# A change to a kernel

A Trainium2 kernel in raw Bass. Each change is traced through the code before it is run; then its result is given, and at the end why.

## The inputs

From the reference program:

~~~python
kernel_name = 'mk_flamingo_gated_d2_seqx_r4_d0dbe0'
~~~

The reference program's inputs, by name, type and shape:

~~~text
x: float32 [4, 512, 512]
ctx_512: float32 [4, 512, 128]
g_xattn: float32 [2]
g_ffn: float32 [2]
L0_ffn_w_gate: float32 [512, 8]
L0_ffn_w_gate_up: float32 [8, 512, 512]
L0_ffn_w_down: float32 [8, 256, 512]
L0_ffn_w_sh_gate_up: float32 [512, 2048]
L0_ffn_w_sh_down: float32 [1024, 512]
L1_ffn_gate_w: float32 [512, 32]
L1_ffn_wg: float32 [32, 512, 192]
L1_ffn_wu: float32 [32, 512, 192]
L1_ffn_wd: float32 [32, 192, 512]
L1_ffn_sg: float32 [512, 384]
L1_ffn_su: float32 [512, 384]
L1_ffn_sd: float32 [384, 512]
~~~

## The kernel

This version passes the check below. Parts that the changes do not touch are left out, as marked.

~~~python
from contextlib import ExitStack
import concourse.bass as bass
from concourse import mybir
ALU = mybir.AluOpType
ACT = mybir.ActivationFunctionType
AX = mybir.AxisListType
F32 = mybir.dt.float32
F32R = mybir.dt.float32r
I32 = mybir.dt.int32
P = 128
B, S, H = 4, 512, 512
TOK = B * S
TT = TOK // P
TPB = S // P
QH, KVH = 32, 8
D = H // QH
G = QH // KVH
KVD = KVH * D
EPS = 1e-5
UNITS = B * KVH
RING = 8
LAG_MAX, LAG_NEG, LAG_EXP, LAG_OUT = 1, 2, 3, 4
SLOTS = TPB * G
PAIR = 2 * D
PLACES = 7
AHEAD = 4
TURN_NEG_AT, TURN_Q_AT, TURN_OUT_AT, SCALE_AT = 2, 5, 6, 14
COPY_OUT_AT, COPY_NEG_AT, COPY_Q_AT = 1, 3, 6
def ring_order(k):
    order = []
    for d in range(SLOTS // 2):
        order += [("max", 2 * d), ("max", 2 * d + 1)]
        order += [("neg", 0)] * (d == TURN_NEG_AT) + [("q", 0)] * (d == TURN_Q_AT and k % 2) + [("out", 0)] * (d == TURN_OUT_AT)
    return [(k, *entry) for entry in order]
RING_ORDER = [entry for k in range(KVH) for entry in ring_order(k)]
RING_BANK = {entry: i % 3 for i, entry in enumerate(RING_ORDER)}
RING_BANK[RING_ORDER[-1]] = 1
def make_attention(nc, layer, t):
    x = t["x"]
    with ExitStack() as ctx:
        def sb(name, shape, dt=F32):
            return ctx.enter_context(nc.sbuf_tensor(f"{name}_{layer}", shape, dt))
        def sem(name):
            return t["sem"]("attn_" + name)
        score_ps = ctx.enter_context(nc.psum_tensor(f"score_ps_{layer}", [P, 2, 2, S], F32))
        ring_ps = ctx.enter_context(nc.psum_tensor(f"ring_ps_{layer}", [P, 3, S], F32))
        out_ps = ctx.enter_context(nc.psum_tensor(f"out_ps_{layer}", [P, S], F32))
# ... lines 48 to 80 left out
        def steps(eng, step):
            for k in range(KVH):
                step(0, k)
            with eng.Fori(1, B) as b:
                for k in range(KVH):
                    step(b, k)
            for k in range(LAG_OUT):
                step(B, k)
        def stage(b, k, lag):
            if isinstance(b, int) and not 0 <= b * KVH + k - lag < UNITS:
                return None
            return b * KVH + (k - lag)
        def batch_head(b, k, lag):
            return b + (k - lag) // KVH, (k - lag) % KVH
        def past(b, k, n):
            return not isinstance(b, int) or b * KVH + k >= n
        def turn_of(b, k):
            if k % 2 == 0 or (isinstance(b, int) and b == B):
                return None
            return b * (KVH // 2) + (k + 3) // 2
        def max_place(b, k, i):
            lag, n = LAG_MAX - (i + AHEAD) // SLOTS, (i + AHEAD) % SLOTS
            return lag, n, stage(b, k, lag)
        def ring(k, what, i=0):
            return ring_ps[:, RING_BANK[k, what, i], :]
# ... lines 106 to 108 left out
            def load_x(b):
                sp.dma_start(x[:, b * TPB:(b + 1) * TPB, :],
                             t["x_rows"][b * S:(b + 1) * S, :].rearrange("(n p) d -> p n d", p=P)).then_inc(x_loaded[b], 16)
# ... lines 112 to 140 left out
            def place_max(b, k):
                if (u := stage(b, k, LAG_NEG)) is None:
                    return
                par, slot = (k - LAG_NEG) % 2, (k - LAG_NEG) % RING
                sp.wait_ge(max_copied, u + 1)
                for part in range(2):
                    sp.dma_start(q_turned[3 + 4 * part:P:64, slot, :, :].bitcast(F32),
                                 max_rows[part * G:(part + 1) * G, par, :].bitcast(F32)).then_inc(max_placed[par], 16)
            def step(b, k):
                place(b, k)
                place_max(b, k)
# ... lines 152 to 154 left out
        def _(pool):
# ... lines 156 to 162 left out
            def root(b, n=0):
                tiles = slice(b * TPB, (b + 1) * TPB)
                pool.wait_ge(ln_var, n + b + 1)
                pool.tensor_tensor(out=rstd[:, tiles], in0=mean_var[:, tiles, 1], in1=minus_half[:, tiles], op=ALU.pow
                                   ).then_inc(ln_rstd, 1)
            def put_v(b, k):
                if (u := stage(b, k, LAG_MAX)) is None:
                    return
                bb, g = batch_head(b, k, LAG_MAX)
                if past(b, k, LAG_MAX + RING):
                    pool.wait_ge(pv_done, TPB * u + (TPB - TPB * RING))
                    pool.nop(nofuse=True)
                pool.tensor_copy(v_ones[:, (k - LAG_MAX) % RING, :, 0:D], ctx_tok[:, bass.ds(bb * TPB, TPB), g * D:(g + 1) * D]
                                 ).then_inc(v_ready, 1)
# ... lines 177 to 189 left out
            def split_q(b, k):
# ... lines 191 to 198 left out
                pool.nop(nofuse=True)
                pool.tensor_copy(q_hi[:, half, pair, :], q_raw[:, pair, :]).then_inc(q_hi_made, 1)
                pool.wait_ge(q_hi_made, turn + 1)
                pool.nop(nofuse=True)
                pool.tensor_tensor(out=q_lo[:, half, pair, :], in0=q_raw[:, pair, :], in1=q_hi[:, half, pair, :].bitcast(F32),
                                   op=ALU.subtract).then_inc(q_split, 1)
            def add_x(b, k):
                if (u := stage(b, k, LAG_OUT)) is None:
                    return
                bb, g = batch_head(b, k, LAG_OUT)
                xu = x[:, bass.ds(bb * TPB, TPB), g * (G * D):(g + 1) * (G * D)]
                pool.wait_ge(out_read, u + 1)
                pool.nop(nofuse=True)
                pool.tensor_tensor(out=xu, in0=xu, in1=scaled[:].rearrange("p (c h) d -> p c (h d)", c=TPB), op=ALU.add
                                   ).then_inc(x_added, 1)
# ... lines 214 to 219 left out
            def step(b, k):
                if isinstance(b, int) and b == 0 and 0 < k < B:
                    root(k)
                split_max(b, k)
                if isinstance(b, int) and b == 0 and k == LAG_MAX:
                    pool.wait_ge(v_gated, 1)
                put_v(b, k)
                split_q(b, k)
                add_x(b, k)
                if isinstance(b, int) and b == B and k >= 1:
                    root(k - 1, B)
            steps(pool, step)
        @block.tensor
        def _(pe):
# ... lines 234 to 255 left out
            def turn_q(b, k):
                if (turn := turn_of(b, k)) is None:
                    return
                pe.wait_ge(ln_done, b * TPB + (TPB if k < 4 else 2 * TPB))
                ring_bank_free(b, k, "q")
                first, pair = (4 if k < 4 else 0), (k + 3) // 2 % 2
                for c in range(TPB):
                    mm = pe.transpose(ring(k, "q")[:, c * P:(c + 1) * P],
                                      xh[:, c, pair, first:first + 4, :].rearrange("p u e -> p (u e)"), ident[:])
                mm.then_inc(q_turns, 1)
            def turn_max(b, k):
                if (u := stage(b, k, LAG_NEG)) is None:
                    return
                pe.wait_ge(max_split, u + 1)
                ring_bank_free(b, k, "neg")
                for c in range(TPB):
                    mm = pe.transpose(ring(k, "neg")[0:2 * G, c * P:(c + 1) * P].bitcast(F32R),
                                      max_parts[:, (k - LAG_NEG) % 2, c, :], ident_r[:])
                mm.then_inc(max_turned, 1)
            def turn_out(b, k):
                if (u := stage(b, k, LAG_OUT)) is None:
                    return
                pe.wait_ge(out_copied, u + 1)
                ring_bank_free(b, k, "out")
                for c in range(TPB):
                    mm = pe.transpose(ring(k, "out")[:, c * P:(c + 1) * P], out_rows[:, c * P:(c + 1) * P], ident[:])
                mm.then_inc(out_turned, 1)
            def head_rows(a):
                return slice(64 * a, 64 * a + 64)
            def score_for_max(b, k, i):
# ... lines 286 to 290 left out
                if n == 0:
                    pe.wait_ge(placed[par], 16 * PLACES * ((u + 2 - par) // 2) if isinstance(u, int) else
                               b * (16 * PLACES * KVH // 2) + 16 * PLACES * ((k - lag) // 2 + 1))
                ring_bank_free(b, k, "max", i)
                rows = head_rows(h % 2)
                pe.matmul(ring(k, "max", i), q_turned[rows, slot, h // 2, c * P:(c + 1) * P],
                          k_turned[rows, slot, :], start=True, stop=True).then_inc(max_scored, 1)
            def score_for_exp(b, k, c, pair, a):
                lag, c = (LAG_EXP, c) if c < TPB else (LAG_EXP - 1, 0)
                if (u := stage(b, k, lag)) is None:
# ... lines 301 to 303 left out
                if n == 0 and a == 1:
                    pe.wait_ge(max_placed[par], 16 * u + (32 if par == 0 else 16))
                if a == 1 and (past(b, k, lag + 1) or n >= 2):
                    pe.wait_ge(exped, 2 * TPB * u + (n - 1))
# ... lines 308 to 312 left out
            def probs_times_v(b, k, c):
                if (u := stage(b, k, LAG_EXP)) is None:
                    return
                if c == 0:
                    pe.wait_ge(v_ready, u + 1)
                    if past(b, k, LAG_EXP + 1):
                        pe.wait_ge(out_copied, u + 0)
                pe.wait_ge(exped, 2 * TPB * u + 2 * c + 2)
                for h in range(G):
                    mm = pe.matmul(out_ps[32 * h:32 * h + 32, :], v_ones[:, (k - LAG_EXP) % RING, c, :],
                                   probs[:, c % 2, h // 2, h % 2, :], start=(c == 0), stop=(c == TPB - 1))
                mm.then_inc(pv_done, 1)
# ... lines 325 to 343 left out
        def _(act):
# ... lines 345 to 349 left out
            def copy_q(b, k):
                if (turn := turn_of(b, k)) is None:
                    return
                act.wait_ge(q_turns, turn + 1)
                if past(b, k, 1):
                    act.wait_ge(q_split, turn + (-1))
                act.activation(q_raw[:, (k + 3) // 2 % 2, :], ring(k, "q"), ACT.Copy).then_inc(q_copied, 1)
            def copy_max(b, k):
                if (u := stage(b, k, LAG_NEG)) is None:
                    return
                par = (k - LAG_NEG) % 2
                act.wait_ge(max_turned, u + 1)
                if past(b, k, LAG_NEG + 2):
                    act.wait_ge(max_placed[par], 16 * u + (0 if par == 0 else -16))
                act.activation(max_rows[:, par, :], ring(k, "neg")[0:2 * G, :], ACT.Copy).then_inc(max_copied, 1)
            def exp(b, k, c, pair):
                if (u := stage(b, k, LAG_EXP)) is None:
                    return
                act.wait_ge(scored, 2 * TPB * u + 2 * c + pair + 1)
                if past(b, k, LAG_EXP + 1) or c >= 2:
                    act.wait_ge(pv_done, TPB * u + (c - 1))
                act.activation(probs[:, c % 2, pair, :, :], score_ps[:, pair, :, :], ACT.Exp,
                               scale=float(D) ** -0.5).then_inc(exped, 1)
            def copy_out(b, k):
                if (u := stage(b, k, LAG_OUT)) is None:
                    return
                act.wait_ge(pv_done, TPB * u + TPB)
                if past(b, k, LAG_OUT + 1):
                    act.wait_ge(out_turned, u + 0)
                act.activation(out_rows[:], out_ps[:], ACT.Copy).then_inc(out_copied, 1)
            def step(b, k):
                for n in range(2 * TPB):
                    exp(b, k, n // 2, n % 2)
                    if n == COPY_OUT_AT:
                        copy_out(b, k)
                    if n == COPY_NEG_AT:
                        copy_max(b, k)
                    if n == COPY_Q_AT:
                        copy_q(b, k)
# ... lines 389 to 392 left out
        def _(dve):
            def moments(b, n=0):
                tiles = range(b * TPB, (b + 1) * TPB)
                for i in tiles:
                    dve.bn_stats(stats[:, i, :], x[:, i, :]).then_inc(ln_stats, 1)
                dve.wait_ge(ln_stats, 2 * TPB * (n + b) + TPB)
                for i in tiles:
                    dve.bn_aggr(mean_var[:, i, :], stats[:, i, :]).then_inc(ln_stats, 1)
                dve.wait_ge(ln_stats, 2 * TPB * (n + b) + 2 * TPB)
                var = mean_var[:, b * TPB:(b + 1) * TPB, 1]
                dve.tensor_scalar(var, var, EPS, None, ALU.add).then_inc(ln_var, 1)
            def normalize(b, c):
                tile = slice(b * TPB + c, b * TPB + c + 1) if isinstance(b, int) else bass.ds(b * TPB + c, 1)
                dve.tensor_scalar(xh[:, c, :, :, :].rearrange("p a u e -> p u a e"),
                                  x[:, tile, :].rearrange("p t (u a e) -> p (t u) a e", u=KVH, a=2),
                                  mean_var[:, tile, 0:1].rearrange("p a o -> p (a o)"), rstd[:, tile],
                                  ALU.subtract, ALU.mult).then_inc(ln_done, 1)
            def next_batch(b, n):
                c, rest = divmod(n, 4)
                if rest:
                    return
                if c == 0:
                    dve.wait_ge(ln_rstd, B)
                    dve.wait_ge(q_turns, b * (KVH // 2) + KVH // 2)
                normalize(b + 1 if isinstance(b, int) else (b + 1) % B, c)
            def split_k(b):
                dve.wait_ge(k_hi_made, b + 1)
                cols = slice(b * S, (b + 1) * S)
                dve.tensor_tensor(k_lo[:, :, cols], ctx_T[:, :, cols], k_hi[:, :, cols].bitcast(F32), ALU.subtract
                                  ).then_inc(k_lo_made, 1)
# ... lines 423 to 428 left out
            def take_max(b, k, i):
                lag, n, u = max_place(b, k, i)
                if u is None:
                    return
                par, c, h = (k - lag) % 2, n // G, n % G
                if n == 0 and past(b, k, lag + 2):
                    dve.wait_ge(max_split, u + (-1))
                dve.wait_ge(max_scored, SLOTS * u + n + 1)
                col = 2 * (h % 2) + h // 2
                dve.tensor_reduce(maxima[:, par, c, col:col + 1], ring(k, "max", i), AX.X, ALU.max).then_inc(max_taken, 1)
            def scale_out(b, k):
                if (u := stage(b, k, LAG_OUT)) is None:
                    return
                turned_out = ring(k, "out").rearrange("p (c h e) -> p (c h) e", c=TPB, h=G)
                dve.wait_ge(out_turned, u + 1)
                dve.reciprocal(recip[:], turned_out[:, :, D]).then_inc(recip_ready, 1)
                dve.wait_ge(recip_ready, u + 1)
                if past(b, k, LAG_OUT + 1):
                    dve.wait_ge(x_added, u + 0)
                dve.tensor_tensor(scaled[:], turned_out[:, :, 0:D],
                                  recip[:, :, None].to_broadcast([P, SLOTS, D]), ALU.mult).then_inc(out_read, 1)
            def step(b, k):
                if isinstance(b, int) and b == 0 and 0 < k < B:
                    dve.wait_ge(x_loaded[k], 16)
                    moments(k)
                    split_k(k)
                if isinstance(b, int) and b == B and k >= 1:
                    dve.wait_ge(x_added, KVH * k)
                    moments(k - 1, B)
                for n in range(SLOTS):
                    take_max(b, k, n)
                    if n == SCALE_AT:
                        scale_out(b, k)
                    if k == KVH // 2:
                        next_batch(b, n)
            steps(dve, step)
            dve.wait_ge(x_added, UNITS)
SCHED = P + 8
PRODUCTS = ((0, 0), (0, 1), (1, 0))
SOFT_SEMS = ("gathered_a", "gathered_b", "accumulated_a", "accumulated_b")
def make_ffn(nc, layer, t):
    x, gate = t["x"], t["gates"][:, 1:2]
    E, F, FS, K = t["E"], t["F"], t["FS"], t["K"]
    HC = H // P
    FC = FS // P
    FK = 2
    FW = F // FK
    NBK = 2
    ROWS = TOK + P
    PAIRS = TT * K
    HOTS = min(4, 2 * HC * F // 512)
    EVERY = max(2, 6 * HC * FC * (B - 1) // PAIRS // 2)
    TABLE_BANK = 4
    with ExitStack() as ctx:
        def sb(name, shape, dt=F32):
            return ctx.enter_context(nc.sbuf_tensor(f"{name}_f{layer}", shape, dt))
        def sem(name):
            return t["sem"]("ffn_" + name)
        def soft_sem(name):
            return t["soft_sems"][layer][name]
        def dram(name, shape, dt=F32):
            return nc.dram_tensor(f"{name}_f{layer}", shape, dt, kind="Internal").ap()
        bank = ctx.enter_context(nc.psum_tensor(f"bank_f{layer}", [P, 8, 512], F32))
        xh_rows = dram("xh_rows", (ROWS, H))
        acc_rows = t["out"] if layer == 1 else dram("acc_rows", (ROWS, H))
        sched_dram = dram("sched_dram", (P, 3), I32)
        stats, mean_var, rstd, minus_half = t["stats"], t["mean_var"], t["rstd"], t["minus_half"]
        with ExitStack() as first_use:
            xh = first_use.enter_context(nc.sbuf_tensor(f"xh_f{layer}", [P, 2, TPB, H], F32))
        x_parts = sb("x_parts", [P, 2, HC, S], F32R)
        w_router = sb("w_router", [P, HC, E])
        logits_T = sb("logits_T", [E, S])
        logits = sb("logits", [P, TT, E])
        with ExitStack() as first_use:
            first_use.enter_context(nc.sbuf_tensor(f"w_gu_even_f{layer}", [P, HC, 2 * F], F32))
            slot_hot = first_use.enter_context(nc.sbuf_tensor(f"slot_hot_f{layer}", [P, HOTS, P], F32R))
            tile_hot = first_use.enter_context(nc.sbuf_tensor(f"tile_hot_f{layer}", [P, HOTS, 3, P], F32R))
        w_gu = sb("w_gu", [P, 2, HC, 2 * F])
        w_dn = sb("w_dn", [FW, 2, FK, H])
        zero_tile = sb("zero_tile", [P, H])
# ... lines 509 to 524 left out
        ones_e, before, before_n = sb("ones_e", [P, E]), sb("before", [P, E]), sb("before_n", [P, E])
# ... lines 526 to 531 left out
        with ExitStack() as first_use:
            def sb_first(name, shape):
                return first_use.enter_context(nc.sbuf_tensor(f"{name}_f{layer}", shape, F32))
            w_sh_gate, w_sh_up = sb_first("w_sh_gate", [P, HC, FS]), sb_first("w_sh_up", [P, HC, FS])
            w_sh_down = sb_first("w_sh_down", [P, FC, H])
            xT = sb_first("xT", [P, HC, TOK])
            silu_T, h_T = sb_first("silu_T", [P, NBK, S]), sb_first("h_T", [P, FC, S])
            w_sh_parts = first_use.enter_context(nc.sbuf_tensor(f"w_sh_parts_f{layer}", [P, 2, 2, HC, P], F32R))
        w_gu_parts = sb("w_gu_parts", [P, 2, 2, HC, 2 * F], F32R)
        w_dn_parts = sb("w_dn_parts", [FW, 2, 2, FK, H], F32R)
        xg_T = sb("xg_T", [P, 2, 2, HC, P], F32R)
        silu_g, h_tok, hg_T = sb("silu_g", [P, 2, F]), sb("h_tok", [P, 2, F]), sb("hg_T", [FW, 2, 2, FK, P], F32R)
        ln_stats, ln_var, ln_rstd, ln_done = sem("ln_stats"), sem("ln_var"), sem("ln_rstd"), sem("ln_done")
# ... lines 545 to 554 left out
        table_ready = sem("table_ready")
        gu_done, silu_done, h_done, y_done, y_read = (sem(n) for n in ("gu_done", "silu_done", "h_done", "y_done", "y_read"))
        acc_set, expert_w = sem("acc_set"), sem("expert_w")
        in_cols, gathered, xg_turned, xg_copied = sem("in_cols"), [soft_sem("gathered_a"), soft_sem("gathered_b")], sem("xg_turned"), sem("xg_copied")
# ... lines 559 to 566 left out
        def y0(c):
            return (y_tok if c < 2 else xg)[:, c % 2, :]
        ZEROED, CONSTS = 13, 21
        block = ctx.enter_context(nc.Block())
        @block.sync
        def _(sp):
# ... lines 573 to 584 left out
            def load_expert(e, half):
                sp.dma_start(w_gu[:, half, :, 0:F], t["wg"](e).rearrange("a (c p) f -> p (a c) f", p=P)).then_inc(expert_w, 16)
                sp.dma_start(w_gu[:, half, :, F:2 * F], t["wu"](e).rearrange("a (c p) f -> p (a c) f", p=P)).then_inc(expert_w, 16)
                sp.dma_start(w_dn[:, half, :, :], t["wd"](e).rearrange("a (c p) h -> p (a c) h", p=FW)).then_inc(expert_w, 16)
# ... lines 589 to 600 left out
            sp.wait_ge(expert_w, 48)
            sp.wait_ge(hot_used, PAIRS)
            load_expert(1, 1)
            with sp.Fori(1, E // 2) as pair:
# ... lines 605 to 619 left out
        def _(pool):
# ... lines 621 to 653 left out
            def slot_one_hot(n):
                k, i = n // TT, n % TT
                if n >= HOTS:
                    pool.wait_ge(hot_used, n - HOTS + 1)
                pool.tensor_scalar(slot_hot[:, n % HOTS, :], count_f[:], slot_of[:, i, k:k + 1], None, ALU.is_equal
                                   ).then_inc(slot_hot_made, 1)
            def add_y0(c):
                pool.wait_ge(y_read, c + 1)
                pool.tensor_tensor(out=x[:, c, :], in0=x[:, c, :], in1=y0(c), op=ALU.add).then_inc(y0_added, 1)
# ... lines 663 to 673 left out
            def gather(i, half):
                pool.wait_ge(in_cols, i + 1)
                pool.nop(nofuse=True)
                pool.indirect_dma_start(xg[:, half, :], None, xh_rows,
                                        bass.IndirectOffsetOnAxis(ap=idx_in[:, half:half + 1], axis=0)
                                        ).then_inc(gathered[half], 16)
            def others_landed(i):
                return pool.value_load(sched[0:1, bass.ds(i, 1), 2:3].rearrange("a i c -> a (i c)"),
                                       min_val=16, max_val=16 * (P // 2))
            def scatter(i, half, others):
                pool.wait_ge(out_cols, i + 1)
                pool.wait_ge(ey_copied, i + 1)
                if others is not None:
                    pool.wait_ge(accumulated[1 - half], others)
                    pool.nop(nofuse=True)
                pool.indirect_dma_start(acc_rows, bass.IndirectOffsetOnAxis(ap=idx_out[:, half:half + 1], axis=0),
                                        y_tok[:, half, :], None, compute_op=ALU.add).then_inc(accumulated[half], 16)
            def step(i, half, others=None):
                if others is None:
                    others = others_landed(i - 2)
                pool.wait_ge(xg_turned, i + 3)
                gather(i + 4, half)
                scatter(i - 2, half, others)
# ... lines 697 to 715 left out
        def _(pe):
            ident = t["ident"]
            def turn_batch(b):
                for c in range(TPB):
                    pe.wait_ge(ln_done, TPB * b + c + 1)
                    if not isinstance(b, int) or TPB * b + c >= 2:
                        pe.wait_ge(xt_copied, TPB * b + (c - 1))
                    for d in range(HC):
                        mm = pe.transpose(bank[:, c % 2, d * P:(d + 1) * P],
                                          xh[:, b % 2, c, d * P:(d + 1) * P], ident[:])
                    mm.then_inc(xt_turned, 1)
            def logits_batch(b):
                pe.wait_ge(router_in, 16)
                pe.wait_ge(xt_copied, TPB * b + TPB)
                if not isinstance(b, int) or b >= 1:
                    pe.wait_ge(lT_copied, b + 0)
                for d in range(HC):
                    mm = pe.matmul(bank[0:E, 2, :], w_router[:, d, :], xT[:, d, bass.ds(b * S, S)],
                                   start=(d == 0), stop=(d == HC - 1))
                mm.then_inc(lT_done, 1)
            def turn_logits(b):
                pe.wait_ge(lT_copied, b + 1)
                if not isinstance(b, int) or b >= 1:
                    pe.wait_ge(logits_in, b + 0)
                pe.nop(nofuse=True)
                for c in range(TPB):
                    mm = pe.transpose(bank[:, 3, c * E:(c + 1) * E], logits_T[:, c * P:(c + 1) * P], ident[0:E, 0:E])
                mm.then_inc(l_turned, 1)
# ... lines 744 to 755 left out
            def rank():
                pe.wait_ge(mask_ready, 1)
                pe.wait_ge(const_set, CONSTS)
                for o, m in ((6, tri), (7, ones_m)):
                    mm = pe.matmul(bank[:, o, 0:TT * E], m[:], mask[:].rearrange("p t e -> p (t e)"), start=True, stop=True)
                mm.then_inc(ranked, 1)
            def table_sum(n):
                pe.wait_ge(slot_hot_made, n + 1)
                pe.wait_ge(tile_hot_made, n + 1)
                mm = pe.matmul(bank[:, TABLE_BANK, 0:3 * P], slot_hot[:, n % HOTS, :],
                               tile_hot[:, n % HOTS, :, :].rearrange("p c t -> p (c t)"),
                               start=(n == 0), stop=(n == PAIRS - 1))
                mm.then_inc(hot_used, 1)
            def shared_gu(g, f):
                n = g * FC + f
                if n >= NBK:
                    pe.wait_ge(h_done, n + (1 - NBK))
                for w, o in ((w_sh_gate, 0), (w_sh_up, 1)):
                    if g > 0:
                        pe.wait_ge(sx_split, g)
                        pe.wait_ge(sw_split, (n - FC) * 2 + o + 1)
                    for d in range(HC):
                        if g == 0:
                            mm = pe.matmul(bank[:, 2 * (n % NBK) + o, :], w[:, d, f * P:(f + 1) * P],
                                           xT[:, d, 0:S], start=(d == 0), stop=(d == HC - 1))
                            continue
                        for j, (w_part, x_part) in enumerate(PRODUCTS):
                            mm = pe.matmul(bank[:, 2 * (n % NBK) + o, :], w_sh_parts[:, o, w_part, d, :],
                                           x_parts[:, x_part, d, :], start=(d == 0 and j == 0),
                                           stop=(d == HC - 1 and j == 2))
                            done = (((n - FC) * 2 + o) * HC + d) * 3 + j
                            if d == HC - 1 and j == 2 and o == 0:
                                mm.then_inc(gate_done, 1)
                            elif d == HC - 1 and j == 2:
                                mm.then_inc(gu_done, 1)
                            if (done + 1) % EVERY == 0 and done // EVERY < PAIRS:
                                table_sum(done // EVERY)
                    if g == 0:
                        mm.then_inc(gate_done if o == 0 else gu_done, 1)
            def shared_group(g):
                for f in range(FC):
                    shared_gu(g, f)
                    if g == 0 and f == 0:
                        rank()
                pe.wait_ge(h_done, g * FC + FC)
                if g == 0:
                    pe.wait_ge(ranks_read, 2)
                for c in range(TPB):
                    if g > 0 or c >= 2:
                        pe.wait_ge(y_read, TPB * g + (c - 1))
                    for f in range(FC):
                        mm = pe.matmul(bank[:, 6 + c % 2, :], h_T[:, f, c * P:(c + 1) * P], w_sh_down[:, f, :],
                                       start=(f == 0), stop=(f == FC - 1))
                    mm.then_inc(y_done, 1)
            for g in range(B):
                shared_group(g)
            pe.wait_ge(y_read, TT)
            def turn_x(i, half):
                if isinstance(i, int):
                    pe.wait_ge(gathered[half], 16 * (i // 2 + 1))
                else:
                    pe.wait_ge(gathered[half], 8 * i + (16 if half == 0 else 8))
                if not isinstance(i, int) or i >= 1:
                    pe.wait_ge(xg_copied, i + 0)
                for d in range(HC):
                    mm = pe.transpose(bank[:, 6, d * P:(d + 1) * P], xg[:, half, d * P:(d + 1) * P], ident[:])
                mm.then_inc(xg_turned, 1)
            def gate_up(i, half, e):
                pe.wait_ge(gu_split, 2 * e + 2)
                pe.wait_ge(xg_copied, i + 1)
                if not isinstance(i, int) or i >= 2:
                    pe.wait_ge(eh_done, i + (-1))
                n, par = 0, pe.snap(e % 2)
                for d in range(HC):
                    for x_part, w_part in PRODUCTS:
                        mm = pe.matmul(bank[:, half, 0:2 * F], xg_T[:, half, x_part, d, :],
                                       w_gu_parts[:, bass.ds(par, 1), w_part, d, :].rearrange("p a f -> p (a f)"),
                                       start=(n == 0), stop=(n == 3 * HC - 1))
                        n += 1
                mm.then_inc(egu_done, 1)
            def turn_h(i, half):
                pe.wait_ge(eh_done, i + 1)
                if not isinstance(i, int) or i >= 1:
                    pe.wait_ge(eh_copied, i + 0)
                for f in range(FK):
                    mm = pe.transpose(bank[0:FW, 7, f * P:(f + 1) * P], h_tok[:, half, f * FW:(f + 1) * FW], ident[:])
                mm.then_inc(eh_turned, 1)
            def down(i, half, e, before=None):
                pe.wait_ge(eh_copied, i + 1)
                if before is not None:
                    pe.wait_ge(ey_copied, before)
                elif not isinstance(i, int) or i >= 2:
                    pe.wait_ge(ey_copied, i + (-1))
                pe.wait_ge(dn_split, e + 1)
# ... lines 850 to 857 left out
            def expert_of(i):
                return pe.value_load(sched[0:1, bass.ds(i, 1), 0:1].rearrange("a i c -> a (i c)"), min_val=0, max_val=E - 1)
            def last_tiles(n):
                return pe.value_load(turns_i[0:1, n:n + 1], min_val=6, max_val=127)
            def step(i, half):
                e_down, e_next = expert_of(i - 2), expert_of(i + 1)
                turn_h(i - 1, 1 - half)
                turn_x(i + 2, half)
                down(i - 2, half, e_down)
                gate_up(i + 1, 1 - half, e_next)
            pe.wait_ge(sched_in, 16)
# ... lines 869 to 878 left out
            turn_pairs = pe.value_load(turns_i[0:1, 3:4], min_val=1, max_val=31)
            with pe.Fori(0, turn_pairs) as pair:
                for i in range(3, 7):
                    step(pair * 4 + i, i % 2)
            left_over = pe.value_load(turns_i[0:1, 4:5], min_val=0, max_val=1)
            left_from = pe.value_load(turns_i[0:1, 5:6], min_val=4, max_val=124)
# ... lines 885 to 891 left out
        def _(act):
            def copy_batch(b):
                for c in range(TPB):
                    act.wait_ge(xt_turned, TPB * b + c + 1)
                    act.activation(xT[:, :, bass.ds(b * S + c * P, P)], bank[:, c % 2, :].rearrange("p (d m) -> p d m", d=HC),
                                   ACT.Copy).then_inc(xt_copied, 1)
            def copy_logits_T(b):
                act.wait_ge(lT_done, b + 1)
                if b >= 1:
                    act.wait_ge(l_turned, b)
                act.activation(logits_T[:], bank[0:E, 2, :], ACT.Copy).then_inc(lT_copied, 1)
            def copy_logits(b):
                act.wait_ge(l_turned, b + 1)
                act.activation(logits[:, b * TPB:(b + 1) * TPB, :].rearrange("p t e -> p (t e)"),
                               bank[:, 3, 0:TPB * E], ACT.Copy).then_inc(logits_in, 1)
# ... lines 907 to 922 left out
            def shared_x_hi(g):
                act.wait_ge(gu_done, g * FC)
                act.activation(x_parts[:, 0, :, :], xT[:, :, g * S:(g + 1) * S], ACT.Copy).then_inc(sx_hi, 1)
            def shared_w_hi(n):
                f = n % FC
                for o, w in ((0, w_sh_gate), (1, w_sh_up)):
                    act.wait_ge(gate_done if o == 0 else gu_done, n)
                    act.activation(w_sh_parts[:, o, 0, :, :], w[:, :, f * P:(f + 1) * P], ACT.Copy).then_inc(sw_hi, 1)
            def shared_silu(g, f):
                n = g * FC + f
                act.wait_ge(gu_done, n + 1)
                if n >= NBK:
                    act.wait_ge(h_done, n + (1 - NBK))
                if g == 0:
                    act.activation(h_T[:, f, :], bank[:, 2 * (n % NBK) + 1, :], ACT.Copy)
                act.activation(silu_T[:, n % NBK, :], bank[:, 2 * (n % NBK), :], ACT.Silu).then_inc(silu_done, 1)
# ... lines 939 to 944 left out
            for c in range(TPB):
                act.wait_ge(y_done, c + 1)
                act.activation(y0(c), bank[:, 6 + c % 2, :], ACT.Copy, scale=gate[:, 0:1]).then_inc(y_read, 1)
            for n in range(FC, B * FC):
# ... lines 949 to 955 left out
            def split_of(i):
                return act.value_load(sched[0:1, bass.ds(i, 1), 1:2].rearrange("a i c -> a (i c)"), min_val=0, max_val=E - 1)
            def gu_hi(e, piece):
                act.wait_ge(expert_w, 48 * e + 48)
                par = e % 2 if isinstance(e, int) else act.snap(e % 2)
                rows = slice(piece * HC // 2, (piece + 1) * HC // 2)
                act.activation(w_gu_parts[:, bass.ds(par, 1), 0, rows, :].rearrange("p a d f -> p (a d f)"),
                               w_gu[:, bass.ds(par, 1), rows, :].rearrange("p a d f -> p (a d f)"), ACT.Copy
                               ).then_inc(gu_hi_done, 1)
            def dn_hi(e):
                par = e % 2 if isinstance(e, int) else act.snap(e % 2)
                act.activation(w_dn_parts[:, bass.ds(par, 1), 0, :, :].rearrange("p a f h -> p (a f h)"),
                               w_dn[:, bass.ds(par, 1), :, :].rearrange("p a f h -> p (a f h)"), ACT.Copy).then_inc(dn_hi_done, 1)
            def x_hi(i, half):
                act.wait_ge(xg_turned, i + 1)
                if not isinstance(i, int) or i >= 2:
                    act.wait_ge(egu_done, i + (-1))
                act.activation(xg_T[:, half, 0, :, :].rearrange("p d m -> p (d m)"), bank[:, 6, :], ACT.Copy).then_inc(xg_hi, 1)
            def h_hi(i, half, before=None):
                act.wait_ge(eh_turned, i + 1)
                if before is not None:
                    act.wait_ge(ey_done, before)
                elif not isinstance(i, int) or i >= 2:
                    act.wait_ge(ey_done, i + (-1))
                act.activation(hg_T[:, half, 0, :, :].rearrange("p f m -> p (f m)"), bank[0:FW, 7, 0:FK * P], ACT.Copy
                               ).then_inc(eh_hi, 1)
            def silu(i, half):
                act.wait_ge(egu_done, i + 1)
                if not isinstance(i, int) or i >= 2:
                    act.wait_ge(eh_done, i + (-1))
                act.activation(silu_g[:, half, :], bank[:, half, 0:F], ACT.Silu).then_inc(esilu_done, 1)
            def y_out(i, half, before=None):
                act.wait_ge(ey_done, i + 1)
                if before is not None:
                    act.wait_ge(accumulated[half], 8 * before)
                elif not isinstance(i, int) or i >= 2:
                    act.wait_ge(accumulated[half], 8 * i + (-8 * half))
                row, weight = (table_sb[:, bass.ds(i, 1), c:c + 1].rearrange("p a c -> p (a c)") for c in range(2))
                act.activation(idx_out[:, half:half + 1], row, ACT.Copy).then_inc(out_cols, 1)
                act.activation(y_tok[:, half, :], bank[:, 2 + half, :], ACT.Copy, scale=weight).then_inc(ey_copied, 1)
            def step(i, half):
# ... lines 997 to 1006 left out
                with act.If(late != 0):
                    dn_hi(late)
            act.wait_ge(y_done, TT)
            gu_hi(0, 0)
            gu_hi(0, 1)
# ... lines 1012 to 1036 left out
        def _(dve):
# ... lines 1038 to 1054 left out
            def then(ins, signal=None, value=None):
                if signal is not None:
                    ins.then_inc(signal, 1)
                    dve.wait_ge(signal, value)
                    return
                count[0] += 1
                ins.then_inc(chain, 1)
                dve.wait_ge(chain, count[0])
            def over_e(a):
                return a[:, :, None].to_broadcast([P, TT, E])
# ... lines 1065 to 1104 left out
            then(dve.tensor_scalar(cnt_i[:], cnt_i[:], P.bit_length() - 1, None, ALU.logical_shift_right))
            then(dve.tensor_scalar(tiles_f[:], cnt_i[:], 1.0, None, ALU.max))
            then(dve.tensor_tensor_scan(ends_f[:], ones_e[:], tiles_f[:], 0.0, ALU.mult, ALU.add))
            then(dve.tensor_tensor(expert_base[:], ends_f[:], tiles_f[:], ALU.subtract))
# ... lines 1109 to 1111 left out
            for i in range(TT):
                ins = dve.max(top_rows[:, i, :], row1[:, i, :])
            then(ins)
            then(dve.tensor_scalar(code_i[:], top_rows[:, :, 0:K], -1.0, None, ALU.add))
# ... lines 1116 to 1135 left out
            then(dve.tensor_tensor(sched_f[:, 1:2], next_e[:], has_next[:], ALU.mult))
            then(dve.tensor_scalar(sched_f[:, 0:1], ncol[:, 0:1], float(E - 1), None, ALU.min))
            then(dve.tensor_scalar(turns_i[:, 0:1], ends_i[:, E - 1:E], 1, None, ALU.logical_shift_right))
            then(dve.tensor_scalar(turns_i[:, 1:2], turns_i[:, 0:1], 2.0, -1.0, ALU.mult, ALU.add))
# ... lines 1140 to 1144 left out
            def over_t(a):
                return a[:, :, None].to_broadcast([P, E, TT])
            first_to, last_from = before, before_n
            then(dve.tensor_scalar(first_to[:], cum_t[:, :, TT - 1], float(P), None, ALU.min))
            then(dve.tensor_scalar(last_from[:], tiles_f[:], float(P), float(-P), ALU.mult, ALU.add))
            then(dve.tensor_tensor(total_t[:], cum_t[:], over_t(last_from), ALU.is_le))
            then(dve.tensor_reduce(last_from[:], total_t[:], AX.X, ALU.add))
            then(dve.tensor_tensor(total_t[:], cum_t[:], over_t(first_to), ALU.is_lt))
            then(dve.tensor_scalar(meets[:], first_to[:], float(P), float(TT), ALU.is_lt, ALU.mult))
            then(dve.tensor_reduce(first_to[:], total_t[:], AX.X, ALU.add))
            then(dve.tensor_tensor(first_to[:], first_to[:], meets[:], ALU.add))
            then(dve.tensor_tensor(meets[:, 0:E - 1], first_to[:, 1:E], last_from[:, 0:E - 1], ALU.is_ge))
            then(dve.tensor_copy(meets[:, E - 1:E], ones_e[:, 0:1]))
            then(dve.scalar_tensor_tensor(meets[:], ends_f[:], tile_f[:, 0:1], meets[:], ALU.is_equal, ALU.mult))
            then(dve.tensor_reduce(has_next[:], meets[:], AX.X, ALU.add))
            then(dve.tensor_scalar(sched_i[:, 2:3], tile_f[:], 1.0, None, ALU.add))
            then(dve.tensor_scalar(sched_i[:, 2:3], sched_i[:, 2:3], 1, None, ALU.logical_shift_right))
            then(dve.scalar_tensor_tensor(next_e[:], sched_i[:, 2:3], -1.0, has_next[:], ALU.add, ALU.add))
            then(dve.tensor_scalar(sched_i[:, 2:3], next_e[:], 16.0, 16.0, ALU.mult, ALU.max))
            dve.tensor_copy(sched_i[:, 0:2], sched_f[:]).then_inc(sched_ready, 1)
            def tile_one_hot(n):
                k, i = n // TT, n % TT
                if n >= HOTS:
                    dve.wait_ge(hot_used, n - HOTS + 1)
                dve.scalar_tensor_tensor(tile_hot[:, n % HOTS, :, :], count_f[:, None, :].to_broadcast([P, 3, P]),
                                         tile_of[:, i, k:k + 1],
                                         entry[:, i, k, :, None].bitcast(F32).to_broadcast([P, 3, P]),
                                         ALU.is_equal, ALU.mult).then_inc(tile_hot_made, 1)
            def hots_of(n, o):
                first = ((n - FC) * 2 + o) * 3 * HC
                return range(min(PAIRS, first // EVERY), min(PAIRS, (first + 3 * HC) // EVERY))
            def shared_x_lo(g):
                dve.wait_ge(sx_hi, g)
                dve.tensor_tensor(x_parts[:, 1, :, :], xT[:, :, g * S:(g + 1) * S], x_parts[:, 0, :, :].bitcast(F32),
                                  ALU.subtract).then_inc(sx_split, 1)
            def shared_w_lo(n, o):
                f = n % FC
                dve.wait_ge(sw_hi, 2 * (n - FC) + o + 1)
                dve.tensor_tensor(w_sh_parts[:, o, 1, :, :], (w_sh_up if o else w_sh_gate)[:, :, f * P:(f + 1) * P],
                                  w_sh_parts[:, o, 0, :, :].bitcast(F32), ALU.subtract).then_inc(sw_split, 1)
            def finish_table():
                dve.wait_ge(hot_used, PAIRS)
                part = tmp[:].rearrange("p t e -> p (t e)")[:, 0:P]
                then(dve.scalar_tensor_tensor(part, bank[:, TABLE_BANK, 0:P], 0.5, spare_f[:].to_broadcast([P, P]),
                                              ALU.is_lt, ALU.mult))
                then(dve.scalar_tensor_tensor(table_sb[:, 0:P, 0], bank[:, TABLE_BANK, 0:P], -1.0, part, ALU.add, ALU.add))
                then(dve.tensor_copy(table_sb[:, 0:P, 1], bank[:, TABLE_BANK, P:2 * P]))
                dve.tensor_tensor(table_sb[:, 0:P, 1], table_sb[:, 0:P, 1], bank[:, TABLE_BANK, 2 * P:3 * P], ALU.add
                                  ).then_inc(table_ready, 1)
            shared_x_lo(1)
            shared_w_lo(FC, 0)
            shared_w_lo(FC, 1)
            for n in range(FC, B * FC):
                g, f = n // FC, n % FC
                for o in range(2):
                    for pair in hots_of(n, o):
                        tile_one_hot(pair)
                    if f + 1 < FC:
                        shared_w_lo(n + 1, o)
                dve.wait_ge(silu_done, n + 1)
                if f == 0:
                    dve.wait_ge(y_done, TPB * g)
                dve.tensor_tensor(h_T[:, f, :], silu_T[:, n % NBK, :], bank[:, 2 * (n % NBK) + 1, :], ALU.mult
                                  ).then_inc(h_done, 1)
                if PAIRS - 1 in hots_of(n, 0) or PAIRS - 1 in hots_of(n, 1):
                    finish_table()
                if f + 1 < FC:
                    continue
                if g + 1 < B:
                    shared_x_lo(g + 1)
                    shared_w_lo(n + 1, 0)
                    shared_w_lo(n + 1, 1)
                for c in range(TPB):
                    dve.wait_ge(y_done, TPB * g + c + 1)
                    if c == 0:
                        dve.wait_ge(y_read, TPB * g)
                    xc = x[:, g * TPB + c, :]
                    dve.scalar_tensor_tensor(xc, bank[:, 6 + c % 2, :], gate[:, 0:1], xc, ALU.mult, ALU.add).then_inc(y_read, 1)
            def split_of(i):
                return dve.value_load(sched[0:1, bass.ds(i, 1), 1:2].rearrange("a i c -> a (i c)"), min_val=0, max_val=E - 1)
            def gu_lo(e, piece):
                dve.wait_ge(gu_hi_done, 2 * e + (piece + 1))
                par = e % 2 if isinstance(e, int) else dve.snap(e % 2)
                rows = slice(piece * HC // 2, (piece + 1) * HC // 2)
                parts = w_gu_parts[:, bass.ds(par, 1), :, rows, :].rearrange("p a s d f -> p (a s) (d f)")
                dve.tensor_tensor(parts[:, 1, :], w_gu[:, bass.ds(par, 1), rows, :].rearrange("p a d f -> p (a d f)"),
                                  parts[:, 0, :].bitcast(F32), ALU.subtract).then_inc(gu_split, 1)
            def dn_lo(e):
                dve.wait_ge(dn_hi_done, e + 1)
                par = e % 2 if isinstance(e, int) else dve.snap(e % 2)
                parts = w_dn_parts[:, bass.ds(par, 1), :, :, :].rearrange("p a s f h -> p (a s) (f h)")
                dve.tensor_tensor(parts[:, 1, :], w_dn[:, bass.ds(par, 1), :, :].rearrange("p a f h -> p (a f h)"),
                                  parts[:, 0, :].bitcast(F32), ALU.subtract).then_inc(dn_split, 1)
            def rows_in(i, half):
                dve.tensor_copy(idx_in[:, half:half + 1], table_sb[:, bass.ds(i, 1), 0:1].rearrange("p a c -> p (a c)")
                                ).then_inc(in_cols, 1)
            def x_lo(i, half):
                dve.wait_ge(xg_hi, i + 1)
                rows_in(i + 2, half)
                dve.tensor_tensor(xg_T[:, half, 1, :, :].rearrange("p d m -> p (d m)"), bank[:, 6, :],
                                  xg_T[:, half, 0, :, :].rearrange("p d m -> p (d m)").bitcast(F32), ALU.subtract
                                  ).then_inc(xg_copied, 1)
            def h_lo(i, half):
                dve.wait_ge(eh_hi, i + 1)
                dve.tensor_tensor(hg_T[:, half, 1, :, :].rearrange("p f m -> p (f m)"), bank[0:FW, 7, 0:FK * P],
                                  hg_T[:, half, 0, :, :].rearrange("p f m -> p (f m)").bitcast(F32), ALU.subtract
                                  ).then_inc(eh_copied, 1)
            def times_up(i, half):
                dve.wait_ge(esilu_done, i + 1)
                if not isinstance(i, int) or i >= 2:
                    dve.wait_ge(eh_turned, i + (-1))
                dve.tensor_tensor(h_tok[:, half, :], silu_g[:, half, :], bank[:, half, F:2 * F], ALU.mult).then_inc(eh_done, 1)
            def step(i, half):
                late = split_of(i - 1)
                with dve.If(late != 0):
                    gu_lo(late, 1)
                times_up(i, half)
                h_lo(i - 1, 1 - half)
                x_lo(i + 2, half)
                e = split_of(i)
                with dve.If(e != 0):
                    gu_lo(e, 0)
                with dve.If(late != 0):
                    dn_lo(late)
# ... lines 1269 to 1295 left out
INPUTS = ["x", "ctx_512", "g_xattn", "g_ffn",
          "L0_ffn_w_gate", "L0_ffn_w_gate_up", "L0_ffn_w_down", "L0_ffn_w_sh_gate_up", "L0_ffn_w_sh_down",
          "L1_ffn_gate_w", "L1_ffn_wg", "L1_ffn_wu", "L1_ffn_wd", "L1_ffn_sg", "L1_ffn_su", "L1_ffn_sd"]
def build_program(nc, arg, out):
    with ExitStack() as ctx:
        x = ctx.enter_context(nc.sbuf_tensor("x_res", [P, TT, H], F32))
        ident = ctx.enter_context(nc.sbuf_tensor("ident", [P, P], F32))
        ident_r = ctx.enter_context(nc.sbuf_tensor("ident_r", [P, P], F32R))
        gates = ctx.enter_context(nc.sbuf_tensor("gates", [P, 2], F32))
        stats = ctx.enter_context(nc.sbuf_tensor("stats", [P, TT, 6], F32))
        mean_var = ctx.enter_context(nc.sbuf_tensor("mean_var", [P, TT, 2], F32))
        rstd = ctx.enter_context(nc.sbuf_tensor("rstd", [P, TT], F32))
        minus_half = ctx.enter_context(nc.sbuf_tensor("minus_half", [P, TT], F32))
        ident_made = ctx.enter_context(nc.semaphore("ident_made"))
        soft_sems = [{name: ctx.enter_context(nc.semaphore(f"{name}_{layer}")) for name in SOFT_SEMS}
                     for layer in range(2)]
        sems = {}
        def sem(name):
            if name not in sems:
                sems[name] = ctx.enter_context(nc.semaphore(name))
            return sems[name]
        with nc.Block() as block:
            @block.gpsimd
            def _(pool):
                pool.memset(ident[:], 0.0).then_inc(ident_made, 1)
                pool.wait_ge(ident_made, 1)
                pool.affine_select(out=ident[:], in_=ident[:], compare_op=ALU.not_equal, fill=1.0, base=0,
                                   pattern=[[-1, P]], channel_multiplier=1).then_inc(ident_made, 1)
            @block.vector
            def _(dve):
                dve.wait_ge(ident_made, 2)
                dve.tensor_copy(ident_r[:], ident[:]).then_inc(ident_made, 1)
# ... lines 1328 to 1349 left out
def kernel(**inputs):
# ... lines 1351 to 1358 left out
    for name, value in laid_out.items():
        a = np.ascontiguousarray(value)
        arrays[f"in_{name}"] = a
        arg[name] = nc.dram_tensor(f"in_{name}", a.shape, mybir.dt.from_np(a.dtype), kind="ExternalInput").ap()
    out = nc.dram_tensor("out_x", (TOK + P, H), F32, kind="ExternalOutput").ap()
# ... lines 1364 to 1367 left out
~~~

## The check

Each version is built for the chip and then run in the instruction-level simulator with its race detector on. The run must end, and the outputs must be finite and agree with the reference within bounds. A version can fail by a data race, a semaphore race, a deadlock, NaN or inf, wrong values, a read of memory that it has not written, or a refusal by the build. The simulator fills memory that was never written with NaN and refuses most reads of bytes that still belong to an earlier tile.

## Change 1, to the kernel above

~~~diff
--- before.py
+++ after.py
@@ -477,8 +477,11 @@
     ROWS = TOK + P
     PAIRS = TT * K
     HOTS = min(4, 2 * HC * F // 512)
-    EVERY = max(2, 6 * HC * FC * (B - 1) // PAIRS // 2)
+    EVERY, DOWN = (4 * HC, 0) if layer == 0 else (3, TPB * FC)
+    GU = 6 * HC * FC // EVERY
     TABLE_BANK = 4
+    def hots_by(g, done, down=0):
+        return (g - 1) * (GU + DOWN) + done // EVERY + down
     with ExitStack() as ctx:
         def sb(name, shape, dt=F32):
             return ctx.enter_context(nc.sbuf_tensor(f"{name}_f{layer}", shape, dt))
@@ -783,13 +786,13 @@
                             mm = pe.matmul(bank[:, 2 * (n % NBK) + o, :], w_sh_parts[:, o, w_part, d, :],
                                            x_parts[:, x_part, d, :], start=(d == 0 and j == 0),
                                            stop=(d == HC - 1 and j == 2))
-                            done = (((n - FC) * 2 + o) * HC + d) * 3 + j
+                            done = ((f * 2 + o) * HC + d) * 3 + j + 1
                             if d == HC - 1 and j == 2 and o == 0:
                                 mm.then_inc(gate_done, 1)
                             elif d == HC - 1 and j == 2:
                                 mm.then_inc(gu_done, 1)
-                            if (done + 1) % EVERY == 0 and done // EVERY < PAIRS:
-                                table_sum(done // EVERY)
+                            if done % EVERY == 0 and hots_by(g, done) <= PAIRS:
+                                table_sum(hots_by(g, done) - 1)
                     if g == 0:
                         mm.then_inc(gate_done if o == 0 else gu_done, 1)
             def shared_group(g):
@@ -806,7 +809,10 @@
                     for f in range(FC):
                         mm = pe.matmul(bank[:, 6 + c % 2, :], h_T[:, f, c * P:(c + 1) * P], w_sh_down[:, f, :],
                                        start=(f == 0), stop=(f == FC - 1))
-                    mm.then_inc(y_done, 1)
+                        if f == FC - 1:
+                            mm.then_inc(y_done, 1)
+                        if DOWN and g > 0 and hots_by(g, 6 * HC * FC, c * FC + f + 1) <= PAIRS:
+                            table_sum(hots_by(g, 6 * HC * FC, c * FC + f + 1) - 1)
             for g in range(B):
                 shared_group(g)
             pe.wait_ge(y_read, TT)
@@ -1170,9 +1176,11 @@
                                          tile_of[:, i, k:k + 1],
                                          entry[:, i, k, :, None].bitcast(F32).to_broadcast([P, 3, P]),
                                          ALU.is_equal, ALU.mult).then_inc(tile_hot_made, 1)
-            def hots_of(n, o):
-                first = ((n - FC) * 2 + o) * 3 * HC
-                return range(min(PAIRS, first // EVERY), min(PAIRS, (first + 3 * HC) // EVERY))
+            made, finished = [0], [False]
+            def tile_one_hots(upto):
+                for n in range(made[0], min(PAIRS, upto)):
+                    tile_one_hot(n)
+                made[0] = max(made[0], min(PAIRS, upto))
             def shared_x_lo(g):
                 dve.wait_ge(sx_hi, g)
                 dve.tensor_tensor(x_parts[:, 1, :, :], xT[:, :, g * S:(g + 1) * S], x_parts[:, 0, :, :].bitcast(F32),
@@ -1197,29 +1205,37 @@
             for n in range(FC, B * FC):
                 g, f = n // FC, n % FC
                 for o in range(2):
-                    for pair in hots_of(n, o):
-                        tile_one_hot(pair)
+                    used = hots_by(g, (f * 2 + o + 1) * HC * 3)
+                    tile_one_hots(used)
                     if f + 1 < FC:
                         shared_w_lo(n + 1, o)
+                if f + 1 < FC:
+                    tile_one_hots(used + HOTS // 2)
                 dve.wait_ge(silu_done, n + 1)
                 if f == 0:
                     dve.wait_ge(y_done, TPB * g)
                 dve.tensor_tensor(h_T[:, f, :], silu_T[:, n % NBK, :], bank[:, 2 * (n % NBK) + 1, :], ALU.mult
                                   ).then_inc(h_done, 1)
-                if PAIRS - 1 in hots_of(n, 0) or PAIRS - 1 in hots_of(n, 1):
+                if not finished[0] and hots_by(g, (f + 1) * 6 * HC) >= PAIRS:
+                    finished[0] = True
                     finish_table()
                 if f + 1 < FC:
                     continue
                 if g + 1 < B:
+                    tile_one_hots(used + HOTS)
                     shared_x_lo(g + 1)
-                    shared_w_lo(n + 1, 0)
-                    shared_w_lo(n + 1, 1)
                 for c in range(TPB):
+                    if DOWN:
+                        tile_one_hots(used + (c + 1) * FC)
+                    if g + 1 < B and c < 2:
+                        shared_w_lo(n + 1, c)
                     dve.wait_ge(y_done, TPB * g + c + 1)
                     if c == 0:
                         dve.wait_ge(y_read, TPB * g)
                     xc = x[:, g * TPB + c, :]
                     dve.scalar_tensor_tensor(xc, bank[:, 6 + c % 2, :], gate[:, 0:1], xc, ALU.mult, ALU.add).then_inc(y_read, 1)
+                    if c + 1 == TPB and g + 1 < B:
+                        tile_one_hots(used + DOWN + HOTS // 2)
             def split_of(i):
                 return dve.value_load(sched[0:1, bass.ds(i, 1), 1:2].rearrange("a i c -> a (i c)"), min_val=0, max_val=E - 1)
             def gu_lo(e, piece):
~~~

### Trace

1. Hunks in order.
   - Constants: `EVERY, DOWN = (4 * HC, 0) if layer == 0 else (3, TPB * FC)`, with new `GU` and `hots_by`.
   - PE gate/up: `done` becomes local to the group and 1-based. Table sums go to bank 4, touching `slot_hot_made`, `tile_hot_made` and `hot_used`.
   - PE down: `y_done` moves inside the f loop, and table sums may follow each down matmul (banks 6 and 7).
   - DVE: `hots_of` becomes the counter `made`, writing `tile_hot`.
   - DVE loop: one-hots are made ahead, `finish_table` is guarded by `finished`, and `shared_w_lo(n + 1, 0/1)` moves into the c loop, before the `y_done` wait.

2. Numbering on PE. HC = 4, so each (f, o) has 12 matmuls and each group 24*FC.
   - Layer 1: EVERY = 3 gives 4 sums per (f, o), GU = 8*FC and DOWN = 4*FC. In group 1 the first sum is at done = 3, `hots_by` = 1, so `table_sum(0)` with start. The last gate/up sum is number 8*FC. Down gives 8*FC + c*FC + f + 1, up to 12*FC. Group 2 begins with 12*FC + 1. Nothing is skipped or repeated.
   - Layer 0: EVERY = 16 and GU = 24*FC // 16. With even FC the groups join exactly. For FC = 4 sums fall at 16, 32, ..., 96, six per group, and group 2 starts at 7. With odd FC the floor still joins, because `done // EVERY` stops at GU in both places.

3. Does every pair get summed, and does `finish_table` get called? DVE needs `hots_by(g, (f + 1) * 6 * HC) >= PAIRS` by g = 3. Layer 1 offers 24*FC + 8*FC = 32*FC, and layer 0 offers 3*GU. PAIRS = 16*K. `FS` and `K` come from `t`, whose lines in `build_program` are partly left out. FC = 1, K = 2 gives exactly 32 of 32 in layer 1, and FC = 4, K = 1 gives 18 against 16 in layer 0. A larger K would leave `sp.wait_ge(hot_used, PAIRS)` unmet, but no printed line gives such a K. This remains an unproved dependence.

4. The exact-fit case, FC = 1, PAIRS = 32, g = 3: sums 25 to 32 occur at done = 3 to 24, and stop is on n = 31. In down `hots_by(3, 24, 1)` = 33, so no sum is issued. DVE has used = 32 after o = 1, then multiplies into `h_T`, then runs `finish_table`, whose wait `hot_used >= 32` needs only tiles already made. `finished[0]` prevents a second call.

5. Can DVE block on a slot that PE cannot free? `tile_one_hot(n)` waits for `hot_used >= n - HOTS + 1`.
   - Gate/up in group g with base U (layer 1): at o = 0 tiles run to U+3, and the last waits for U with HOTS = 4, or U+2 with HOTS = 2. PE in that half needs `sx_split`, `sw_split` for (n, 0) and `h_done >= n - 1`, all issued earlier (group 0's `h_done` by Pool, the rest by DVE). At o = 1 the last tile U+7 waits for at most U+6. PE is then in o = 1, whose `sw_split` was posted before the loop (group 1, f = 0), in the previous iteration or at c = 1 of the previous group. Each sum uses a tile already made, so it progresses.
   - Ahead by HOTS // 2: index used + 1 waits for used - 2. Ahead by HOTS at the group end: index used + HOTS - 1 waits for used. PE reaches used right after its last gate/up matmul, with those tiles made and no new DVE signal needed. These close.

6. Down. At c, `tile_one_hots(used + (c + 1) * FC)` makes at most index used + (c+1)*FC - 1. For FC = 1, HOTS = 4, c = 3 that is used + 3, already made. For FC = 4, HOTS = 2, c = 1 the last index used + 7 waits for used + 6, reached inside PE's down c = 1. PE entered c = 1 on `y_read >= 4g`, and the tiles it needs come in order before the blocked one. At c = 0 PE needs `y_read >= 4g - 1`, given by the previous group, and `h_done >= g*FC + FC`, posted by DVE before the c loop. The tail `tile_one_hots(used + DOWN + HOTS // 2)` waits for at most used + DOWN - 2 (or - 1 with HOTS = 2), and PE's c = 3 needs only `y_read >= 4g + 2`, already posted. There is no cycle.

7. Moved `shared_w_lo(n + 1, c)` for c = 0 and 1. Its wait is `sw_hi >= 2*(n + 1 - FC) + o + 1`. `shared_w_hi(n + 1)` on ACT waits for `gate_done` and `gu_done` at n + 1, posted by PE before down. The caller lines on ACT are left out, but these printed waits need nothing from the c loop. PE wants this `sw_split` only in the next group, after c = 3 of down, and down c = 0 and c = 1 do not wait for it. The order o = 0 then o = 1 is kept, so the `sw_split` counts still mean the same halves. At g = 3 the guard skips both.

8. Are overwrites of `w_sh_parts` still ordered? The lo part for o is written after `sw_hi`, which followed the gate or up matmuls that read the old one. The wait sits inside `shared_w_lo` and moved with it. `shared_x_lo(g + 1)` keeps its place and its `sx_hi` wait.

9. Slots of `tile_hot`: tile n reuses n % HOTS after `hot_used >= n - HOTS + 1`, and that increment is attached to the matmul that read the previous occupant. The Trainium skill's TensorE page says matmuls complete in program order, so the count identifies tiles. The Pool side `slot_one_hot` has the same wait and needs no DVE progress beyond PE's sums. Its caller is left out. `load_expert(1, 1)`, which overwrites these slots, is behind `hot_used >= PAIRS`.

10. PSUM: could a table sum inside a down group break its partial sum? The Trainium skill's PSUM page says `first_mm` clears bits only in the written bank's zero region. Bank 4 takes only table sums here, `start` is on n = 0 alone, and banks 0-3 and 6-7 hold the others. DVE reads bank 6 or 7 while PE may write bank 4, so those accesses have separate banks. DVE reads bank 4 only after PAIRS, when PE writes it no more.

11. `y_done` is attached at f == FC - 1 before `table_sum`, so it still marks the last down matmul, once per c. For g = 0 the `g > 0` test excludes sums. `gate_done` and `gu_done` at g > 0 are unchanged, and `h_T` is still rewritten only after `y_done >= TPB * g`. ACT's `y_done >= TT` gate for `gu_hi` covers overlap with first-use buffers. A later sum would read only `slot_hot` and `tile_hot`.

12. Operands and names: no new instruction form or buffer appears. `hots_by` and `DOWN` are visible to both closures, and `used` is set before every use. `made` never goes backward, so `tile_hot_made` counts each pair once.

13. Weighing: the riskiest new access is the down-phase table sum with its one-hot made ahead. It is closed by `dve.wait_ge(hot_used, n - HOTS + 1)` and `pe.wait_ge(tile_hot_made, n + 1)`. What remains is the capacity count of step 3, which would show as a hang if K were large for FC. The forecast is that the version passes.

Verdict before the run: it passes the check (chance of passing: 86 in 100).

### Result

The version passed the check. It also gave the right result on a Trainium2 chip.

## Why change 1 passed

A near version deadlocked:

~~~text
DeadlockException: Deadlock detected!
simulate(): machine quiescent with 21 timeline(s) still parked — deadlock:
  core 0 I-4969: parked on SemWait { wait: SyncWait { sync_type: semaphore, id: 198, ant_name: Some("ffn_gu_split"), wait_mode: sem_ge_reg, wait_value: None, wait_reg: Some("SP_tmp_4966") }, receive_overhead_ns: 0 }
  core 0 I-5153: parked on SemWait { wait: SyncWait { sync_type: semaphore, id: 179, ant_name: Some("ffn_table_ready"), wait_mode: sem_ge_imm, wait_value: Some(1), wait_reg: None }, receive_overhead_ns: 8 }
[cut]
~~~

From that version to this one:

~~~diff
--- before.py
+++ after.py
@@ -1177,5 +1177,5 @@
                                          entry[:, i, k, :, None].bitcast(F32).to_broadcast([P, 3, P]),
                                          ALU.is_equal, ALU.mult).then_inc(tile_hot_made, 1)
-            made = [0]
+            made, finished = [0], [False]
             def tile_one_hots(upto):
                 for n in range(made[0], min(PAIRS, upto)):
@@ -1217,5 +1217,6 @@
                 dve.tensor_tensor(h_T[:, f, :], silu_T[:, n % NBK, :], bank[:, 2 * (n % NBK) + 1, :], ALU.mult
                                   ).then_inc(h_done, 1)
-                if used >= PAIRS > used - 6 * HC // EVERY:
+                if not finished[0] and hots_by(g, (f + 1) * 6 * HC) >= PAIRS:
+                    finished[0] = True
                     finish_table()
                 if f + 1 < FC:
~~~

The easiest place to break is the one call of `finish_table()`, because it holds the only printed `.then_inc(table_ready, 1)`. The table count seen once per `f` moves unevenly.

In layer 0, `EVERY` is 16 and 24 products pass per `f`, so with even FC the count runs 1, 3, 4, 6. In layer 1 it moves by 8 inside a group, but by 8 + 4*FC across a down phase.

The near version asked `used >= PAIRS > used - 6 * HC // EVERY`, a window of 1 in layer 0 and 8 in layer 1. A PAIRS of 32 in layer 0 lies between 31 and 33, and 32 > 32 is false. In layer 1 a PAIRS inside the down jump is missed too. The call is then never issued. The message shows a wait parked on `ffn_table_ready` for 1; the wait on `ffn_gu_split` is likely downstream. Which layer parked is not printed.

This version tests `hots_by(g, (f + 1) * 6 * HC) >= PAIRS` behind `finished`, so any jump past PAIRS up to the last test at g = 3 makes the call exactly once. By then all PAIRS one-hots are issued, so `dve.wait_ge(hot_used, PAIRS)` can be met. The rule comes from the code: a one-time trigger must fire for every step size.

The trace in hindsight. The forecast was right. Steps 3 and 4 decided it: the threshold must be reached by g = 3, and `finished` stops a second call. Steps 5 and 6 closed the slot waits. Recounted: layer 1 reaches 2*12*FC + 8*FC = 32*FC, and layer 0 with FC = 4 reaches 18. The trace did not work out a PAIRS that falls inside a down phase of group 1 or 2; the monotone test in step 3 covers it. Step 3 rested on K and FS, whose values are not printed, and the pass settles that capacity doubt. Steps 7 and 9 rested partly on left-out callers on ACT and Pool.

To carry over. When a change makes a build-time counter advance by uneven steps or jump between phases, list its values at each place that tests it, and check that the one-time call behind the test fires exactly once for every target, with its waits already fed.
